# A change to a kernel

A Trainium2 kernel in raw Bass. Each change is traced through the code before it is run; then its result is given, and at the end why.

## The inputs

From the reference program:

~~~python
kernel_name = 'mk_gnn_ffn_d2_gnn_r16_f707b8'
~~~

The reference program's inputs, by name, type and shape:

~~~text
x: float32 [3125, 256]
src: int32 [100000]
dst: int32 [100000]
edge_attr_64: float32 [100000, 64]
L0_gnn_W1: float32 [320, 512]
L0_gnn_b1: float32 [512]
L0_gnn_W2: float32 [512, 256]
L0_gnn_b2: float32 [256]
L0_ffn_gate_w: float32 [256, 16]
L0_ffn_gate_b: float32 [16]
L0_ffn_w1: float32 [16, 256, 512]
L0_ffn_w2: float32 [16, 256, 512]
L0_ffn_w3: float32 [16, 512, 256]
L1_gnn_W: float32 [256, 256]
L1_gnn_b: float32 [256]
L1_ffn_attention_mask: float32 [8, 1, 1, 256]
L1_ffn_wr: float32 [256, 1]
L1_ffn_br: float32 [1]
L1_ffn_w1: float32 [256, 1024]
L1_ffn_b1: float32 [1024]
L1_ffn_w2: float32 [1024, 256]
L1_ffn_b2: float32 [256]
~~~

## The kernel

This version passes the check below. Parts that the changes do not touch are left out, as marked.

~~~python
from contextlib import ExitStack
import concourse.bass as bass
from concourse import mybir
ALU = mybir.AluOpType
ACT = mybir.ActivationFunctionType
AX = mybir.AxisListType
F32 = mybir.dt.float32
BF16 = mybir.dt.bfloat16
F16 = mybir.dt.float16
I32 = mybir.dt.int32
U32 = mybir.dt.uint32
N = 3125
NT = 25
D = 256
NE = 100000
E0 = 782
EL = NE - 127 * E0
EC = 784
CH = 782
SL = 1848
SLP = 1920
NSB = SLP // 128
NB8 = SL // 8
KT = 44
KR = 126
GE = 1024
NG = 98
NQ = NG + NT - 1
# ... lines 29 to 34 stand in the diff
NS = 64
SC = 1024
PADNODE = 4095
# ... lines 38 to 53 left out
HB = 28600
# ... lines 55 to 61 left out
PASSES = [list(range(0, 10)), list(range(10, 19)), list(range(19, 25))]
PAIRS = [[p[i:i + 2] for i in range(0, len(p), 2)] for p in PASSES]
ALL_PAIRS = [pr for p in PAIRS for pr in p]
# ... lines 65 to 73 stand in the diff
    def __call__(self, shape, dt=F32):
        n = 1
        for s in shape:
            n *= s
        words = n if dt not in (BF16, F16) else (n + 1) // 2
        assert self.at + words <= HB, (self.at, words)
        v = self.arena[:, self.at:self.at + words]
        self.at += words
        if dt in (BF16, F16):
            v = v.bitcast(dt)[:, 0:n]
        elif dt != F32:
            v = v.bitcast(dt)
        if len(shape) == 2:
            v = v.rearrange("p (a b) -> p a b", b=shape[1])
        elif len(shape) == 3:
            v = v.rearrange("p (a b c) -> p a b c", b=shape[1], c=shape[2])
        return v
class Lane:
    def __init__(self, e):
        self.e, self.got, self.n, self.at = e, {}, {}, None
    def wait_ge(self, sem, val):
        if val > self.got.get(sem.name, 0):
            self.e.wait_ge(sem, val)
            self.got[sem.name] = val
    def done(self, ins, sem):
        ins.then_inc(sem, 1)
        self.n[sem.name] = self.n.get(sem.name, 0) + 1
        self.at = (sem, self.n[sem.name])
        return self.at
    def hold(self):
        if self.at:
            self.wait_ge(*self.at)
def bc(ap, axis, n):
    v = ap.unsqueeze(axis)
    shape = list(v.shape)
    shape[axis] = n
    return v.broadcast_to(shape)
def row(v):
    return v.rearrange("(a n) -> a n", a=1)
# ... lines 113 to 124 left out
def program(nc, x, src, dst, attr, gW1, gb1, gW2, gb2, gate_w, gate_b, ew1, ew2, ew3,
            cW, cb, amask, wr, br, fw1, fb1, fw2, fb2, out):
    ctx = ExitStack()
    with ctx:
        def sb(name, shape, dt=F32):
            return ctx.enter_context(nc.sbuf_tensor(name, shape, dt))
# ... lines 131 to 134 left out
        PS = [ctx.enter_context(nc.psum_tensor(f"ps{i}", [128, 512], F32)) for i in range(8)]
        X = sb("X", [128, NT, D])
        XB = sb("XB", [128, NT, D])
        ident = sb("ident", [128, 128])
        iof = sb("iof", [128, 128])
        iop = sb("iop", [128, 1])
        tri = sb("tri", [128, 128])
        ones = sb("ones", [128, 128])
# ... lines 143 to 148 left out
        agg = wkb[:, 0:NT * 65].rearrange("p (t f) -> p t f", f=65)
# ... lines 150 to 175 left out
        iob4 = sb("iob4", [128, 128, 4], BF16)
# ... lines 177 to 182 left out
        notfirst = sb("notfirst", [128, NX, NT], BF16)
        upto = sb("upto", [128, 128], BF16)
        onesb = sb("onesb", [128, 128], BF16)
        io64f = sb("io64f", [128, NS])
        ones16 = sb("ones16", [128, 128], F16)
        padt = sb("padt", [1, 128], I32)
        gf = sb("gf", [128, 1], I32)
        gst = sb("gst", [128, 1])
        cf = sb("cf", [128, 7], I32)
        cst = sb("cst", [128, 7])
        ioc = sb("ioc", [128, 7])
        ioj = sb("ioj", [128, NSB])
# ... lines 195 to 203 stand in the diff
        slo = sb("slo", [128, EC], BF16)
        shi = sb("shi", [128, EC], BF16)
        cn = sb("cn", [128, NT])
        ei = sb("ei", [128, NS], I32)
        newx = sb("newx", [128, NS], I32)
        tok_out = sb("tok_out", [128, NS], U32)
        arena = sb("arena", [128, HB])
        xt_d = nc.dram_tensor("xt_scr", [NT * 128, D], F32).ap()
        y2_d = nc.dram_tensor("y2_scr", [NT * 256, D], F32).ap()
        a_d = nc.dram_tensor("a_scr", [SL * 75 * 128], F16).ap()
        xh_d = nc.dram_tensor("xh_scr", [NT * 128, D], F32).ap()
        x3_d = nc.dram_tensor("x3_scr", [NT * 128, D], F32).ap()
        y_d = nc.dram_tensor("y_scr", [NT * 128, 512], F16).ap()
        dc_d = nc.dram_tensor("dc_scr", [CH * 128], I32).ap()
# ... lines 218 to 242 stand in the diff
        Df = Cut(arena, ca.at + GE)([GE])
        oh = ca([DB * 2, 128, 4], BF16)
        ringb = ring.bitcast(BF16).rearrange("p a (r f two) -> p a r f two", two=2, f=64)
        r1b = r1.bitcast(BF16).rearrange("p a (r f two) -> p a r f two", two=2, f=64)
        ringf = ring.rearrange("p a (r f) -> p a r f", f=64)
        r1f = r1.rearrange("p a (r f) -> p a r f", f=64)
# ... lines 249 to 270 stand in the diff
        mx = ca([NT, 8])
        mi = ca([NT, 8], U32)
        HT = ca([2, 4, 512])
        mlp_end = ca.at
        ca = Cut(arena, mlp_end)
# ... lines 276 to 281 left out
        base = ca([NX])
        slot = ca([NT * 2])
        cmp = ca([NS, NX])
# ... lines 285 to 290 left out
        ca = Cut(arena, weights_at)
# ... lines 292 to 296 left out
        ca = Cut(arena)
        xsb = ca([4, D])
        xT = ca([2, D])
        hs = ca([HID])
        hid = ca([2, HID])
# ... lines 302 to 316 left out
        ca = Cut(arena)
# ... lines 318 to 327 left out
        ca = Cut(arena)
# ... lines 329 to 357 left out
        ld_gf, ld_cf, ld_src, ld_w0, ld_w1, ld_f, ld_cw, ld_x = (
            sem("ld_" + n) for n in ("gf", "cf", "src", "w0", "w1", "f", "cw", "x"))
        st_dp, st_dc, st_zero, ld_D, ld_DS = (sem(n) for n in ("st_dp", "st_dc", "st_zero", "ld_D", "ld_DS"))
# ... lines 361 to 372 left out
        g_iota = sem("g_iota")
        (a_seg, a_cry, a_sum, a_sq, a_rs0, a_xh0, a_xt, a_ct, a_ht, a_rs1, a_xh1, a_xt1, a_exp, a_cols, a_deg, a_cw, a_xT, a_silu, a_adj,
         a_rs2, a_xn, a_yh, a_ct2, a_rs3, a_xh3, a_xt3, a_h3, a_scl) = (sem("a_" + n) for n in (
            "seg", "cry", "sum", "sq", "rs0", "xh0", "xt", "ct", "ht", "rs1", "xh1", "xt1", "exp", "cols", "deg", "cw", "xT", "silu", "adj",
            "rs2", "xn", "yh", "ct2", "rs3", "xh3", "xt3", "h3", "scl"))
        (v_own, v_once, v_pad, v_goff, v_cmp, v_drel, v_r1, v_oh, v_lo, v_agg, v_ohl, v_x1, v_ag1, v_nm1, v_lg, v_ex,
         v_hid, v_yb, v_onehot, v_c2, v_ag2, v_nm2, v_yl, v_ev, v_x3, v_ag3, v_nm3, v_res, v_cnt3,
         v_y) = (sem("v_" + n) for n in (
# ... lines 381 to 389 stand in the diff
            cut0 = (NG - 1) * GE
            e.wait_ge(v_pad, 1)
            eng.dma_start(gf[1:NG - 1, :], dst[GE:cut0].rearrange("(g c) -> g c", c=GE)[:, 0:1],
                          allow_slow_non_contiguous=True).then_inc(ld_gf, 16)
            eng.dma_start(gf[NG - 1:NG, :], row(dst[cut0:cut0 + 1])).then_inc(ld_gf, 16)
            eng.dma_start(dp_d[0:cut0].rearrange("(p c) -> p c", c=GE),
                          dst[0:cut0].rearrange("(p c) -> p c", c=GE)).then_inc(st_dp, 16)
            eng.dma_start(row(dp_d[cut0 + PADS:NG * GE]), row(dst[cut0:NE])).then_inc(st_dp, 16)
            e.wait_ge(g_iota, 1)
            eng.dma_start(row(dp_d[cut0:cut0 + PADS]), neg1[:, :]).then_inc(st_dp, 16)
            e.wait_ge(v_pad, 2)
            for k in range(6):
                eng.dma_start(cf[:, k:k + 1], dst[k * 16384:(k + 1) * 16384].rearrange("(p c) -> p c", c=128)[:, 0:1],
                              allow_slow_non_contiguous=True).then_inc(ld_cf, 16)
# ... lines 404 to 425 stand in the diff
            eng.dma_start(cWn, cW.rearrange("(k p) n -> p k n", p=128)).then_inc(ld_cw, 16)
            for g in GROUPS:
                a, b = g[0], g[-1] + 1
                e.wait_ge(a_xh1, b)
                eng.dma_start(xt_d[a * 128:b * 128, :].rearrange("(t p) d -> p t d", p=128), XB[:, a:b, :]).then_inc(st_xt, 16)
            def expert_weights(i):
                s, m = i % NW, lane_slot(i)
                e.wait_ge(v_once, V_EI)
                e.wait_ge(v_once, V_SLOT)
                e.wait_ge(p_h2, i - NW + 1)
                fresh = eng.value_load(newx[0:1, m:m + 1], min_val=0, max_val=1)
                with eng.If(fresh):
                    r = eng.value_load(ei[0:1, m:m + 1], min_val=0, max_val=NX - 1)
                    eng.dma_start(W1[:, s, :, :], ev1[:, bass.ds(r * 2, 2), :]).then_inc(ld_e1[s], 16)
                    r = eng.value_load(ei[0:1, m:m + 1], min_val=0, max_val=NX - 1)
                    eng.dma_start(W2[:, s, :, :], ev2[:, bass.ds(r * 2, 2), :]).then_inc(ld_e2[s], 16)
# ... lines 442 to 444 left out
                e.wait_ge(p_y, i - NW + 1)
                e.wait_ge(p_once, P_IDS)
                fresh = eng.value_load(newx[0:1, m:m + 1], min_val=0, max_val=1)
                with eng.If(fresh):
                    r = eng.value_load(ei[0:1, m:m + 1], min_val=0, max_val=NX - 1)
                    eng.dma_start(W3[:, s, :, :], ev3[:, bass.ds(r * 4, 4), :]).then_inc(ld_e3[s], 16)
# ... lines 451 to 459 left out
            def adjacency(n, k):
# ... lines 461 to 464 left out
                e.wait_ge(p_deg, NCS)
                if o + AB0 >= NAB:
                    e.wait_ge(p_adj, SL // 4)
# ... lines 468 to 488 left out
            def pairs_in(g):
# ... lines 490 to 493 left out
                e.wait_ge(p_y, NS)
                e.wait_ge(p_adj, SL // 4)
# ... lines 496 to 523 left out
        def pool_program(eng):
            e = Lane(eng)
            def iota(ap, pattern, sem_, base=0, cm=0):
# ... lines 527 to 555 stand in the diff
                                   bass.IndirectOffsetOnAxis(ap=gpi[0:NQ, 0:1], axis=0)).then_inc(ld_D, 16)
            e.wait_ge(v_once, V_IDX)
            e.wait_ge(st_dc, 96)
            for into, frm in ((Dg, dc_d), (Sg, sc_d)):
                for k in range(NSB):
                    e.wait_ge(p_seg, 3 * (k + NSB * (into is Sg)))
                    eng.indirect_dma_start(into[:, k, :], None, frm.rearrange("(i c) -> i c", c=128),
                                           bass.IndirectOffsetOnAxis(ap=cidx[:, k:k + 1], axis=0)).then_inc(ld_DS, 16)
            def tokens(i):
                m = lane_slot(i)
                e.wait_ge(v_once, V_IDS)
                e.wait_ge(st_xt, 16 * NGR)
                e.wait_ge(p_xT, i - 3)
                eng.indirect_dma_start(xsb[:, i % 4, :], None, xt_d,
                                       bass.IndirectOffsetOnAxis(ap=tok_in[:, m:m + 1], axis=0)).then_inc(ld_xs[i % 4], 16)
# ... lines 571 to 580 left out
            for k in range(KT):
# ... lines 582 to 584 left out
                for i in range(NEV):
                    e.wait_ge(st_A[i], 16 * len(range(i, (SL + 15) // 16, NEV)))
                eng.indirect_dma_start(yv[0:KR, k, :], None, y_d[0:y_rows(k), :],
                                       bass.IndirectOffsetOnAxis(ap=yidx[0:KR, k:k + 1], axis=0)).then_inc(ld_yv[k % NYV], 16)
            def results(g):
                a, b = g[0], g[-1] + 1
                e.wait_ge(v_res, b)
                eng.dma_start(xh_d[a * 128:b * 128, :].rearrange("(t p) d -> p t d", p=128), XB[:, a:b, :]).then_inc(st_x3, 16)
                eng.dma_start(x3_d[a * 128:b * 128, :].rearrange("(t p) d -> p t d", p=128), X[:, a:b, :]).then_inc(st_x3, 16)
                f = min(b, NT - 1)
                if a < f:
                    eng.dma_start(out[a * 128:f * 128, :].rearrange("(t p) d -> p t d", p=128), X[:, a:f, :]).then_inc(st_out, 16)
                if b == NT:
                    eng.dma_start(out[(NT - 1) * 128:N, :], X[0:N - (NT - 1) * 128, NT - 1, :]).then_inc(st_out, 16)
            for pr in ALL_PAIRS:
                results(pr)
            def pull(r, into, frm, sem_):
                e.wait_ge(v_once, V_GID)
                e.wait_ge(st_x3, 16 * 2 * NP_)
                e.wait_ge(p_k, KT * len(PASSES))
                eng.indirect_dma_start(into[:, r, :], None, frm,
                                       bass.IndirectOffsetOnAxis(ap=gid[:, r:r + 1], axis=0)).then_inc(sem_, 16)
# ... lines 607 to 611 left out
            for r in range(NR):
                e.wait_ge(v_y, r + 1)
                e.wait_ge(v_once, V_SID)
                e.wait_ge(st_out, 16 * (NP_ + 1))
                eng.indirect_dma_start(
                    out, bass.IndirectOffsetOnAxis(ap=sid[:, r:r + 1], axis=0), x3g[:, r, :], None,
# ... lines 618 to 624 stand in the diff
            eng.dma_start(w1a, gW1[0:64, :]).then_inc(ld_w0, 16)
            eng.dma_start(w1b, gW1[64:320, :].rearrange("(k p) n -> p k n", p=128)).then_inc(ld_w0, 16)
            eng.dma_start(w2g, gW2.rearrange("(k p) n -> p k n", p=128)).then_inc(ld_w0, 16)
            eng.dma_start(b1g[:, :], gb1.rearrange("(c p) -> p c", p=128), allow_slow_non_contiguous=True).then_inc(ld_w0, 16)
            eng.dma_start(b2g[:, :], row(gb2).broadcast_to([128, D])).then_inc(ld_w0, 16)
            eng.dma_start(gw[:, :, :], gate_w.rearrange("(k p) n -> p k n", p=128)).then_inc(ld_w0, 16)
            eng.dma_start(gb[:, :], row(gate_b).broadcast_to([128, NX])).then_inc(ld_w0, 16)
            eng.dma_start(cbr[:, :], row(cb).broadcast_to([128, D])).then_inc(ld_w1, 16)
            eng.dma_start(wrr[:, :], wr.rearrange("d o -> o d").broadcast_to([128, D])).then_inc(ld_w1, 16)
# ... lines 634 to 652 stand in the diff
                    eng.activation(XB[:, t, :], X[:, t, :], ACT.Identity, scale=1.0 / D,
                                   accum_out=mv[:, t, 0:1]).then_inc(a_sum, 1)
                if 44 <= m < 44 + NT:
                    t = m - 44
                    e.wait_ge(v_once, V_NM0)
# ... lines 658 to 660 left out
                if m == 44 + NT:
                    e.wait_ge(a_sq, NT)
                    eng.activation(rs[:, :], mv[:, :, 1], ACT.Sqrt, bias=epsc[:, 0:1], scale=1.0 / D).then_inc(a_rs0, 1)
                if 84 <= m < 84 + NT:
                    e.wait_ge(v_once, V_SHIFT0)
# ... lines 666 to 668 left out
            def turned(gi):
                if gi < NGR:
                    n = 128 * len(GROUPS[gi])
                    e.wait_ge(p_tp, gi + 1)
                    e.wait_ge(p_hid, 4 * (gi - 1))
                    e.wait_ge(v_agg, gi + 1)
                    eng.activation(CT[0:64, gi % 2, 0:n], PS[7][0:64, 0:n], ACT.Identity).then_inc(a_ct, 1)
            def gate_in(gi, c):
                if 0 <= gi < NGR:
                    n = 128 * len(GROUPS[gi])
                    e.wait_ge(p_gt, 2 * gi + c + 1)
                    if gi:
                        e.wait_ge(p_gm, GROUPS[gi][0])
                    eng.activation(XT1[:, c, 0:n], PS[c][:, 0:n], ACT.Identity).then_inc(a_xt1, 1)
            turned(0)
            for gi in range(NGR + 2):
                if gi < NGR:
                    n = 128 * len(GROUPS[gi])
                    for c in range(4):
                        e.wait_ge(p_hid, 4 * gi + c + 1)
                        if gi > 1:
                            e.wait_ge(p_out, GROUPS[gi - 2][-1] + 1)
# ... lines 691 to 709 left out
            e.wait_ge(p_out, NT)
            e.wait_ge(p_hid, 4 * NGR)
            eng.dma_start(f1, fw1.rearrange("(k p) n -> p k n", p=128)).then_inc(ld_f, 16)
            eng.dma_start(f2, fw2.rearrange("(k p) n -> p k n", p=128)).then_inc(ld_f, 16)
            for h in range(2):
                to = (CB, BB)[h]
                for q in range(4):
                    n = min(512, SLP - 512 * q)
                    e.wait_ge(p_cols, 4 * h + q + 1)
                    eng.activation(to[:, 512 * q:512 * q + n], PS[4 + q % 2][:, 0:n], ACT.Identity).then_inc(a_cols, 1)
            e.wait_ge(p_once, P_CW)
            eng.activation(cWT[:, :, :], PS[7][:, :].rearrange("p (a b) -> p a b", b=256), ACT.Identity).then_inc(a_cw, 1)
            def tokens_turned(i):
                e.wait_ge(p_xT, i + 1)
# ... lines 724 to 736 left out
            for i in range(NS):
# ... lines 738 to 740 left out
                e.wait_ge(p_h1, i + 1)
# ... lines 742 to 744 left out
            e.wait_ge(v_once, V_DEG)
            eng.activation(dinv[:, :], dinv[:, :], ACT.Sqrt).then_inc(a_deg, 1)
            for gi, g in enumerate(COMB):
# ... lines 748 to 752 left out
                for t in g:
                    normalize(t, a_xn)
                    e.wait_ge(a_xn, t + 1)
                    e.wait_ge(p_y, NS)
                    e.wait_ge(p_h2, NS)
                    eng.activation(yhl[:, t, 0:256], XB[:, t, :], ACT.Identity, scale=YS).then_inc(a_yh, 1)
            for q, pr in enumerate(ALL_PAIRS):
                a, b, n = pr[0], pr[-1] + 1, 128 * len(pr)
                for t in pr:
                    e.wait_ge(v_ev, t + 1)
                    eng.activation(XB[:, t, :], XB[:, t, :], ACT.Identity, scale=dinv[:, t:t + 1]).then_inc(a_scl, 1)
# ... lines 764 to 766 left out
                eng.activation(CT2[:, q % 2, :, 0:n], PS[TBANK[q]][:, :].rearrange("p (c n) -> p c n", c=2)[:, :, 0:n],
                               ACT.Identity).then_inc(a_ct2, 1)
# ... lines 769 to 774 left out
            def selected_turned(gi):
                n = 128 * len(GROUPS3[gi])
                for c in range(2):
                    e.wait_ge(p_xt3, 2 * gi + c + 1)
                    e.wait_ge(p_h3, 8 * (gi - 1))
                    e.wait_ge(p_k, KT * len(PASSES))
                    eng.activation(XT3[:, gi % 2, c, 0:n], PS[c][:, 0:n], ACT.Identity).then_inc(a_xt3, 1)
# ... lines 782 to 792 left out
        def vector_program(eng):
            e = Lane(eng)
            def own(ins):
                e.done(ins, v_own)
# ... lines 797 to 805 left out
                e.done(eng.scalar_tensor_tensor(nm[:, a:b], mv[:, a:b, 0], -1.0, rs[:, a:b], ALU.mult, ALU.mult), sem_)
            e.done(eng.memset(gf[:, :], 0), v_pad)
# ... lines 808 to 831 stand in the diff
            own(eng.tensor_copy(gpi[0:NQ, :], gq[0:NQ, :]))
            e.done(eng.scalar_tensor_tensor(hp128[0:NQ, :], iop[0:NQ, :], 1.0, gq[0:NQ, :], ALU.mult, ALU.subtract), v_once)
            own(eng.tensor_scalar(tmp, PS[7][:, 0:NQ], -1.0, None, ALU.add))
            e.hold()
            e.done(eng.tensor_scalar(goff, tmp, 128.0, float(LASTROW), ALU.mult, ALU.min), v_goff)
            own(eng.tensor_tensor(hq, ioq, tmp, ALU.subtract))
            e.hold()
# ... lines 839 to 844 stand in the diff
            e.hold()
            own(eng.tensor_scalar(cf[:, :], cf[:, :], 2731, None, ALU.mult))
            e.hold()
# ... lines 848 to 918 stand in the diff
                    rest_one(k + 2)
                e.wait_ge(p_seg, k - DB + 2)
                e.done(eng.tensor_tensor(oh[:, 2 * s:2 * s + 4, :, :], bc(iob4[:, :, :], 1, 4),
                                         bc(drel[:, k:k + 2, :].rearrange("p k (g r) -> p (k g) r", r=4), 2, 128),
# ... lines 923 to 926 left out
                if k == 40:
                    e.wait_ge(a_sum, NT)
                    e.hold()
                    e.done(eng.tensor_scalar(nm[:, :], mv[:, :, 0], -1.0, None, ALU.mult), v_once)
                if k == 80:
                    e.wait_ge(a_rs0, 1)
                    e.hold()
# ... lines 934 to 949 stand in the diff
                e.hold()
                e.done(eng.tensor_tensor(agg[:, a:b, 0:64], agg[:, a:b, 0:64], bc(cn[:, a:b], 2, 64), ALU.mult), v_agg)
            for gi in range(NGR + 2):
                if 0 < gi <= NGR:
# ... lines 954 to 958 left out
                    for t in g:
                        e.wait_ge(p_out, t + 1)
# ... lines 961 to 965 left out
                if 0 <= gi - 2 < NGR:
                    g = GROUPS[gi - 2]
                    e.wait_ge(p_gm, g[-1] + 1)
# ... lines 969 to 976 left out
                if gi == 3:
                    e.wait_ge(ld_DS, 16 * 2 * NSB)
# ... lines 979 to 991 left out
            e.wait_ge(p_once, P_POS)
# ... lines 993 to 1155 left out
            for n in range(len(PASSES)):
# ... lines 1157 to 1160 left out
                e.wait_ge(p_k, KT * (n + 1))
# ... lines 1162 to 1175 left out
            own(eng.tensor_scalar(jk[:, 1:2], padc[:, :], -3.0e38, None, ALU.mult))
            def pads_last(ap):
# ... lines 1178 to 1184 stand in the diff
            e.done(eng.tensor_scalar(vv, wm, 0.0, 0.0, ALU.is_ge, ALU.add, accum_out=cnt3[:, 0:1]), v_cnt3)
            e.wait_ge(p_tot, 1)
            own(eng.tensor_scalar(one[:, 2:3], PS[5][:, 0:1], float(KEEP), None, ALU.is_lt))
            e.hold()
            own(eng.tensor_scalar(one[:, 0:1], one[:, 2:3], -2.0, 1.0, ALU.mult, ALU.add))
            own(eng.tensor_scalar(one[:, 1:2], one[:, 2:3], float(N - 2 * KEEP + 1), float(KEEP), ALU.mult, ALU.add))
# ... lines 1191 to 1217 left out
            e.wait_ge(p_once, P_TWO)
# ... lines 1219 to 1249 left out
            e.wait_ge(p_once, P_RID)
# ... lines 1251 to 1272 left out
                    e.done(eng.scalar_tensor_tensor(x3g[:, r, :], yz[:, r % 2, :], wg[:, r:r + 1], x3g[:, r, :],
                                                    ALU.mult, ALU.add), v_y)
# ... lines 1275 to 1306 stand in the diff
                    e.wait_ge(v_r1, k + 1)
                    eng.matmul(z[:, 0:64], hot, r1b[:, s, r, :, 1], start=False, stop=False)
                    e.wait_ge(ld_ring[m % RA], 16 * (m // RA + 1))
                    ins = eng.matmul(z[:, 0:64], hot, ringb[:, m % RA, r, :, 1], start=False, stop=(m == 0 and r == 7))
                if m:
# ... lines 1312 to 1317 stand in the diff
                for j, t in enumerate(tiles):
                    ins = eng.transpose(PS[bank][0:parts, j * 128:(j + 1) * 128], src_of(t), ident[:, :])
# ... lines 1320 to 1332 left out
            for gi in range(NGR + 2):
                if gi < NGR:
                    n, s = 128 * len(GROUPS[gi]), gi % 2
                    for c in range(4):
                        z = PS[3 + c % 2]
                        e.wait_ge(a_ht, 4 * gi + c - 1)
                        e.wait_ge(a_xt, GROUPS[gi][-1] + 1)
# ... lines 1340 to 1343 left out
                        eng.matmul(z[:, 0:n], w1a[:, c * 128:(c + 1) * 128], CT[0:64, s, 0:n], start=False,
                                   stop=True).then_inc(p_hid, 1)
                        if c == 1:
                            turned(gi + 1)
                if 0 < gi <= NGR:
                    g, s = GROUPS[gi - 1], (gi - 1) % 2
                    for j, t in enumerate(g):
# ... lines 1351 to 1355 left out
                        ins.then_inc(p_out, 1)
# ... lines 1357 to 1363 left out
                if 0 <= gi - 2 < NGR:
                    g = GROUPS[gi - 2]
                    e.wait_ge(v_lg, gi - 2)
                    for j, t in enumerate(g):
# ... lines 1368 to 1371 left out
                        ins.then_inc(p_gm, 1)
            e.wait_ge(v_once, V_M)
# ... lines 1374 to 1376 left out
            ins.then_inc(p_once, 1)
            e.wait_ge(v_once, V_COLS)
# ... lines 1379 to 1585 left out
~~~

## The check

Each version is built for the chip and then run in the instruction-level simulator with its race detector on. The run must end, and the outputs must be finite and agree with the reference within bounds. A version can fail by a data race, a semaphore race, a deadlock, NaN or inf, wrong values, a read of memory that it has not written, or a refusal by the build. The simulator fills memory that was never written with NaN and refuses most reads of bytes that still belong to an earlier tile.

## Change 1, to the kernel above

~~~diff
--- before.py
+++ after.py
@@ -29,6 +29,7 @@
 LASTROW = (NE - GE) // 8
 PADS = NG * GE - NE
 RA = 8
+G_ALL = 24
 DB = 6
 NX = 16
 HID = 512
@@ -65,9 +66,9 @@
 NP_ = len(ALL_PAIRS)
 TBANK = [7] * 10 + [7, 0, 1]
 OBANK = [3] * 5 + [6] * 5 + [6, 2, 7]
-(V_CST, V_STA, V_DF, V_IDX, V_NM0, V_SHIFT0, V_COLS, V_M, V_SLOT, V_SLOT1, V_SLOT2, V_EI, V_IDS, V_DEG, V_DINV, V_TWO, V_RID,
- V_GID, V_SID) = range(1, 20)
-P_STA, P_UB, P_POS, P_CW, P_IDS, P_TWO, P_RID = range(1, 8)
+(V_CST, V_STA, V_DF, V_IDX, V_CNT3, V_NM0, V_SHIFT0, V_COLS, V_M, V_SLOT, V_SLOT1, V_SLOT2, V_EI, V_IDS, V_DEG, V_DINV, V_TWO, V_RID,
+ V_GID, V_SID) = range(1, 21)
+P_STA, P_CNT, P_CNT3, P_ROW, P_POS, P_CW, P_IDS, P_TWO, P_RID = range(1, 10)
 class Cut:
     def __init__(self, arena, at=0):
         self.arena, self.at = arena, at
@@ -195,9 +196,9 @@
         us1 = sb("us1", [128, NSB])
         n75 = sb("n75", [128, NSB])
         cidx = sb("cidx", [128, NSB], U32)
-        m42 = sb("m42", [128, 42])
-        rmod = sb("rmod", [128, 1])
         nod = sb("nod", [128, KT])
+        spread = sb("spread", [128, KR])
+        cnt42 = sb("cnt42", [128, KT])
         yidx = sb("yidx", [128, KT], U32)
         tab = sb("tab", [128, 8, 15], I32)
         late = sb("late", [128, NR])
@@ -218,25 +219,23 @@
         sc_d = nc.dram_tensor("sc_scr", [CH * 128], I32).ap()
         dp_d = nc.dram_tensor("dp_scr", [NG * GE], I32).ap()
         ca = Cut(arena)
-        azf = ca([512])
-        early = ca.at
+        azf = ca([D])
         srci, s1, s2 = (ca([EC], I32) for _ in range(3))
-        big = ca([NT, NQ])
-        store = Cut(arena, early)([NQ, 65])
-        ca = Cut(arena, early + NQ * 65)
+        flags = ca([7, SLP], F16)
         ioq = ca([NQ])
         cmpg = ca([NQ])
         gq = ca([1])
         gpi = ca([1], U32)
         hp128 = ca([1])
         hq = ca([NQ])
+        hqi = ca([NQ], I32)
         keep = ca([NQ])
         goff = ca([NQ], I32)
-        qlast = ca([NT], I32)
+        tmp = ca([NQ])
+        sp2 = ca([KR])
+        carry = ca([2, 65])
         r1 = ca([DB, 512])
         drel = ca([NQ, 8], BF16)
-        tmp = ca([NQ])
-        ioh = ca([NT])
         ring = ca([RA, 512])
         lo = ca([DB, 8, 65], BF16)
         Di = Cut(arena, ca.at)([GE], I32)
@@ -249,22 +248,17 @@
         Dr = Df[0:NQ, :].rearrange("q (p r) -> q r p", r=8)
         attr_v = attr.rearrange("(a r) f -> a (r f)", r=8)
         TOP = HB - 3 * SLP
-        io16j = Cut(arena, TOP - SLP // 2)([SLP], F16)
-        assert ca.at <= TOP - SLP // 2
+        assert ca.at <= TOP
+        io16j = Cut(arena, TOP)([SLP], F16)
         ca = Cut(arena, TOP)
         Hg = ca([NSB, 128], I32)
         Dg = ca([NSB, 128], I32)
         Sg = ca([NSB, 128], I32)
-        carry = Cut(arena, TOP - SLP // 2)([2, 65])
-        cmpc = Cut(arena, TOP)([2, SLP], F16)
-        prod = Cut(arena, TOP + SLP)([SLP])
-        ub = Cut(arena, TOP + 2 * SLP)([SLP])
         Cf = Dg.bitcast(F32)
         Bf = Sg.bitcast(F32)
         ca = Cut(arena, 10240)
         cWn = ca([2, D])
         weights_at = ca.at
-        assert early + NQ * 65 <= weights_at
         CT = ca([2, 512])
         XT1 = ca([2, 512])
         lg = ca([NT, NX])
@@ -381,9 +375,9 @@
             "own", "once", "pad", "goff", "cmp", "drel", "r1", "oh", "lo", "agg", "ohl", "x1", "ag1", "nm1", "lg", "ex",
             "hid", "yb", "onehot", "c2", "ag2", "nm2", "yl", "ev", "x3", "ag3", "nm3", "res", "cnt3",
             "y"))
-        (p_once, p_drel, p_seg, p_deg, p_xt, p_tp, p_hid, p_out, p_gt, p_gm, p_xT, p_h1, p_h2, p_y, p_cmp,
+        (p_once, p_drel, p_seg, p_deg, p_xt, p_tp, p_hid, p_out, p_gt, p_gm, p_xT, p_h1, p_h2, p_y,
          p_cols, p_adj, p_k, p_t3, p_conv, p_tot, p_xt3, p_h3, p_y3) = (sem("p_" + n) for n in (
-            "once", "drel", "seg", "deg", "xt", "tp", "hid", "out", "gt", "gm", "xT", "h1", "h2", "y", "cmp",
+            "once", "drel", "seg", "deg", "xt", "tp", "hid", "out", "gt", "gm", "xT", "h1", "h2", "y",
             "cols", "adj", "k", "t3", "conv", "tot", "xt3", "h3", "y3"))
         def sync_program(eng):
             e = Lane(eng)
@@ -404,22 +398,13 @@
             eng.dma_start(cf[0:13, 6:7], dst[6 * 16384:6 * 16384 + 13 * 128].rearrange("(p c) -> p c", c=128)[:, 0:1],
                           allow_slow_non_contiguous=True).then_inc(ld_cf, 16)
             eng.dma_start(cf[13:14, 6:7], row(dst[781 * 128:781 * 128 + 1])).then_inc(ld_cf, 16)
-            e.wait_ge(v_pad, 3)
-            eng.dma_start(srci[0:127, 0:E0], src[0:127 * E0].rearrange("(p c) -> p c", c=E0)).then_inc(ld_src, 16)
-            eng.dma_start(srci[127:128, 0:EL], src[127 * E0:NE].rearrange("(p c) -> p c", c=EL)).then_inc(ld_src, 16)
-            cut1 = (CH - 1) * 128
-            for d_, s_ in ((dc_d, dst), (sc_d, src)):
-                eng.dma_start(d_[0:cut1].rearrange("(p c) -> p c", c=1408),
-                              s_[0:cut1].rearrange("(p c) -> p c", c=1408)).then_inc(st_dc, 16)
-                eng.dma_start(row(d_[cut1:NE]), row(s_[cut1:NE])).then_inc(st_dc, 16)
-                e.wait_ge(g_iota, 3)
-                eng.dma_start(row(d_[NE:CH * 128]), padt[:, 0:CH * 128 - NE]).then_inc(st_dc, 16)
             e.wait_ge(v_goff, 1)
             for k in range(NQ):
                 e.wait_ge(p_seg, k - RA + 1)
                 r = eng.value_load(goff[0:1, k:k + 1], min_val=0, max_val=LASTROW)
                 eng.dma_start(ring[:, k % RA, :], attr_v[bass.ds(r, 128), :]).then_inc(ld_ring[k % RA], 16)
                 if k == 40:
+                    e.wait_ge(g_iota, G_ALL)
                     for j in range(2):
                         eng.dma_start(y2_d[j * NT * 128 + N:(j + 1) * NT * 128, :], azf[0:NT * 128 - N, 0:D]).then_inc(st_zero, 16)
             e.wait_ge(v_agg, NGR)
@@ -527,29 +512,29 @@
                 eng.iota(ap, pattern=pattern, base=base, channel_multiplier=cm,
                          allow_small_or_imprecise_dtypes=True).then_inc(sem_, 1)
             eng.memset(neg1[:, :], -1).then_inc(g_iota, 1)
-            eng.memset(azf, 0.0).then_inc(g_iota, 1)
-            eng.memset(padt[:, :], PADNODE).then_inc(g_iota, 1)
-            iota(iof[:, :], [[1, 128]], g_iota)
             iota(iop[:, :], [[0, 1]], g_iota, cm=1)
             iota(ioq, [[1, NQ]], g_iota)
-            iota(ioh, [[1, NT]], g_iota)
+            iota(iof[:, :], [[1, 128]], g_iota)
             iota(ioc[:, :], [[128, 7]], g_iota, cm=1)
+            iota(io16j, [[1, SLP]], g_iota)
+            eng.memset(padt[:, :], PADNODE).then_inc(g_iota, 1)
+            iota(iob4[:, :, :], [[1, 128], [0, 4]], g_iota)
             iota(ioj[:, :], [[128, NSB]], g_iota, cm=1)
-            iota(io16j, [[1, SLP]], g_iota)
-            iota(m42[:, :], [[-3, 42]], g_iota, cm=1)
+            iota(nod[:, :], [[KR, KT]], g_iota, base=3, cm=1)
+            iota(spread[:, :], [[1, KR]], g_iota, cm=-3)
+            eng.memset(azf, 0.0).then_inc(g_iota, 1)
             iota(io16[:, :], [[1, NX]], g_iota)
             iota(io25[:, :], [[128, NT]], g_iota)
             iota(iob25[:, :], [[1, NT]], g_iota)
-            iota(iob4[:, :, :], [[1, 128], [0, 4]], g_iota)
             iota(iob2[:, :, :], [[1, 128], [0, 2]], g_iota)
             iota(io64[:, :], [[128, NS]], g_iota)
             iota(iop1[:, :], [[0, 1]], g_iota, base=1, cm=1)
             iota(iotk[:, :, :], [[1, NT], [NT, 2]], g_iota)
-            eng.memset(notfirst[:, :, :], 1.0).then_inc(g_iota, 1)
-            e.wait_ge(g_iota, 20)
+            eng.memset(notfirst[:, :, 1:NT], 1.0).then_inc(g_iota, 1)
             eng.memset(notfirst[:, :, 0:1], 0.0).then_inc(g_iota, 1)
             iota(tab[:, 7, :], [[1, 15]], g_iota, base=1)
             iota(late[:, :], [[128, NR]], g_iota, cm=1)
+            eng.memset(onesb[:, :], 1.0).then_inc(g_iota, 1)
             e.wait_ge(v_once, V_STA)
             e.wait_ge(st_dp, 48)
             eng.indirect_dma_start(Di[0:NQ, :], None, dp_d.rearrange("(g c) -> g c", c=GE),
@@ -618,7 +603,14 @@
                     bounds_check=N - 1, oob_is_err=False).then_inc(st_fin, 16)
         def scalar_program(eng):
             e = Lane(eng)
-            e.wait_ge(ld_cf, 128)
+            e.wait_ge(v_goff, 1)
+            cut1 = (CH - 1) * 128
+            for d_, s_ in ((dc_d, dst), (sc_d, src)):
+                eng.dma_start(d_[0:cut1].rearrange("(p c) -> p c", c=1408),
+                              s_[0:cut1].rearrange("(p c) -> p c", c=1408)).then_inc(st_dc, 16)
+                eng.dma_start(row(d_[cut1:NE]), row(s_[cut1:NE])).then_inc(st_dc, 16)
+                e.wait_ge(g_iota, 7)
+                eng.dma_start(row(d_[NE:CH * 128]), padt[:, 0:CH * 128 - NE]).then_inc(st_dc, 16)
             eng.dma_start(X[:, 0:NT - 1, :], x[0:(NT - 1) * 128, :].rearrange("(t p) d -> p t d", p=128)).then_inc(ld_x, 16)
             e.wait_ge(v_pad, 4)
             eng.dma_start(X[0:N - (NT - 1) * 128, NT - 1, :], x[(NT - 1) * 128:N, :]).then_inc(ld_x, 16)
@@ -634,19 +626,25 @@
             eng.dma_start(brr[:, :], br.rearrange("(a n) -> a n", a=1).broadcast_to([128, 1])).then_inc(ld_w1, 16)
             eng.dma_start(fb1c[:, :], fb1.rearrange("(c p) -> p c", p=128), allow_slow_non_contiguous=True).then_inc(ld_w1, 16)
             eng.dma_start(fb2r[:, :], row(fb2).broadcast_to([128, D])).then_inc(ld_w1, 16)
+            e.wait_ge(v_pad, 3)
+            eng.dma_start(srci[0:127, 0:E0], src[0:127 * E0].rearrange("(p c) -> p c", c=E0)).then_inc(ld_src, 16)
+            eng.dma_start(srci[127:128, 0:EL], src[127 * E0:NE].rearrange("(p c) -> p c", c=EL)).then_inc(ld_src, 16)
             def normalize(t, sem_):
                 eng.activation(XB[:, t, :], X[:, t, :], ACT.Identity, bias=nm[:, t:t + 1],
                                scale=rs[:, t:t + 1]).then_inc(sem_, 1)
             def x_turned(t):
                 e.wait_ge(p_xt, t + 1)
-                eng.activation(XB[:, t, :], PS[4 + t % 2][:, 0:256], ACT.Identity).then_inc(a_xt, 1)
-            e.wait_ge(v_once, V_IDX)
+                eng.activation(XB[:, t, :], PS[7][:, 0:256], ACT.Identity).then_inc(a_xt, 1)
+            e.wait_ge(v_goff, 2)
             for m in range(NQ):
+                window = eng.value_load(hqi[0:1, m:m + 1], min_val=0, max_val=NT - 1)
                 e.wait_ge(p_seg, m + 1)
                 if m + 1 < NQ:
-                    eng.activation(carry[:, m % 2, :], PS[m % 4][:, 0:65], ACT.Identity,
+                    eng.activation(carry[:, m % 2, :], PS[4 + m % 3][:, 0:65], ACT.Identity,
                                    scale=keep[:, m + 1:m + 2]).then_inc(a_cry, 1)
-                eng.activation(store[:, m, :], PS[m % 4][:, 0:65], ACT.Identity).then_inc(a_seg, 1)
+                e.wait_ge(a_seg, m)
+                eng.activation(agg[:, bass.ds(window, 1), :].rearrange("p a b -> p (a b)"), PS[4 + m % 3][:, 0:65],
+                               ACT.Identity).then_inc(a_seg, 1)
                 if 8 <= m < 8 + NT:
                     t = m - 8
                     e.wait_ge(ld_x, 32)
@@ -808,24 +806,24 @@
             e.done(eng.memset(cf[:, :], PADNODE), v_pad)
             e.done(eng.memset(srci[:, EL:EC], PADNODE), v_pad)
             e.done(eng.memset(X[:, NT - 1, :], 0.0), v_pad)
+            own(eng.memset(ones[:, :], 1.0))
             own(eng.memset(ones16[:, :], 1.0))
-            own(eng.memset(ones[:, :], 1.0))
             own(eng.memset(epsc[:, :], LNEPS))
-            e.wait_ge(g_iota, 21)
+            e.wait_ge(g_iota, 3)
+            e.wait_ge(ld_gf, 32)
+            e.hold()
+            own(eng.memset(gf[0:1, :], 0))
+            e.hold()
+            own(eng.tensor_scalar(gf[:, :], gf[:, :], 7, None, ALU.logical_shift_right))
+            e.hold()
+            own(eng.tensor_tensor(gst[:, :], gf[:, :], iop[:, :], ALU.add))
+            e.hold()
+            e.done(eng.tensor_scalar(cmpg[0:NG, :], ioq[0:NG, :], gst[0:NG, 0:1], None, ALU.is_ge), v_cmp)
+            e.wait_ge(g_iota, 4)
             own(eng.tensor_scalar(ident[:, :], iof[:, :], iop[:, 0:1], None, ALU.is_equal))
             own(eng.tensor_scalar(tri[:, :], iof[:, :], iop[:, 0:1], None, ALU.is_gt))
-            own(eng.memset(onesb[:, :], 1.0))
             own(eng.tensor_scalar(upto[:, :], iof[:, :], iop[:, 0:1], -1.0, ALU.is_le, ALU.mult))
             e.done(eng.tensor_scalar(padc[:, :], iop[:, :], float(N - (NT - 1) * 128), None, ALU.is_ge), v_once)
-            e.wait_ge(ld_gf, 32)
-            e.hold()
-            own(eng.memset(gf[0:1, :], 0))
-            e.hold()
-            own(eng.tensor_scalar(gf[:, :], gf[:, :], 7, None, ALU.logical_shift_right))
-            e.hold()
-            own(eng.tensor_tensor(gst[:, :], gf[:, :], iop[:, :], ALU.add))
-            e.hold()
-            e.done(eng.tensor_scalar(cmpg[0:NG, :], ioq[0:NG, :], gst[0:NG, 0:1], None, ALU.is_ge), v_cmp)
             e.wait_ge(p_once, P_STA)
             own(eng.tensor_scalar(gq[0:NQ, :], PS[6][0:NQ, 0:1], -1.0, None, ALU.add))
             e.hold()
@@ -839,6 +837,7 @@
             own(eng.tensor_scalar(hp128[0:NQ, :], hp128[0:NQ, :], 128.0, None, ALU.mult))
             own(eng.tensor_tensor(keep[:, 1:NQ], hq[:, 1:NQ], hq[:, 0:NQ - 1], ALU.is_equal))
             own(eng.memset(keep[:, 0:1], 0.0))
+            e.done(eng.tensor_copy(hqi, hq), v_goff)
             e.wait_ge(ld_cf, 128)
             e.hold()
             own(eng.memset(cf[0:1, 0:1], 0))
@@ -848,71 +847,53 @@
             own(eng.tensor_scalar(cf[:, :], cf[:, :], 13, None, ALU.logical_shift_right))
             e.hold()
             own(eng.tensor_tensor(cst[:, :], cf[:, :], ioc[:, :], ALU.add))
+            e.wait_ge(g_iota, 6)
             e.hold()
             for k in range(7):
-                e.wait_ge(p_cmp, k - 1)
-                e.done(eng.tensor_scalar(cmpc[:, k % 2, :], io16j, cst[:, k:k + 1], None, ALU.is_ge), v_cmp)
-            own(eng.tensor_tensor(big, bc(ioh, 2, NQ), bc(hq, 1, NT), ALU.is_ge))
-            e.hold()
-            own(eng.tensor_reduce(tmp[:, 0:NT], big, AX.X, ALU.add))
-            e.hold()
-            own(eng.tensor_scalar(qlast, tmp[:, 0:NT], -1.0, None, ALU.add))
-            ql = e.at
+                e.done(eng.tensor_scalar(flags[:, k, :], io16j, cst[:, k:k + 1], None, ALU.is_ge), v_cmp)
             e.wait_ge(ld_D, 16)
             e.done(eng.tensor_scalar(Df[0:NQ, :], Di[0:NQ, :], hp128[0:NQ, 0:1], None, ALU.subtract), v_once)
-            e.wait_ge(p_once, P_UB)
-            for q in range(4):
-                own(eng.tensor_tensor(ub[:, 480 * q:480 * q + 480], io16j[:, 480 * q:480 * q + 480], PS[q][:, 0:480], ALU.subtract))
-            own(eng.tensor_scalar(nod[:, 0:42], m42[:, :], 0.0, None, ALU.is_ge))
-            e.hold()
-            own(eng.scalar_tensor_tensor(nod[:, 0:42], m42[:, :], 2.0, nod[:, 0:42], ALU.is_le, ALU.mult))
-            e.hold()
-            own(eng.tensor_tensor(prod[:, 0:42], nod[:, 0:42], m42[:, :], ALU.mult))
-            e.hold()
-            own(eng.tensor_reduce(rmod[:, :], prod[:, 0:42], AX.X, ALU.add))
-            own(eng.tensor_copy(m42[:, :], nod[:, 0:42]))
-            e.hold()
-            own(eng.tensor_tensor(prod[:, 0:SL].rearrange("p (k s) -> p k s", s=42), ub[:, 0:SL].rearrange("p (k s) -> p k s", s=42),
-                                  bc(m42[:, :], 1, KT), ALU.mult))
-            e.hold()
-            own(eng.tensor_reduce(nod[:, :], prod[:, 0:SL].rearrange("p (k s) -> p k s", s=42), AX.X, ALU.add))
-            e.hold()
-            own(eng.tensor_scalar(nod[:, :], nod[:, :], 3.0, rmod[:, 0:1], ALU.mult, ALU.add))
-            e.hold()
-            own(eng.tensor_scalar(nod[:, :], nod[:, :], 3.0, float(NT * 128 - 1), ALU.add, ALU.min))
-            e.hold()
-            own(eng.tensor_copy(yidx[:, :], nod[:, :]))
-            own(eng.tensor_tensor(prod.rearrange("p (k s) -> p k s", s=128), ub.rearrange("p (k s) -> p k s", s=128),
-                                  bc(ident[:, :], 1, NSB), ALU.mult))
-            e.hold()
-            own(eng.tensor_reduce(us1[:, :], prod.rearrange("p (k s) -> p k s", s=128), AX.X, ALU.add))
-            e.hold()
-            own(eng.tensor_scalar(n75[:, :], us1[:, :], -75.0, -75.0, ALU.mult, ALU.add))
-            own(eng.tensor_tensor(us1[:, :], ioj[:, :], us1[:, :], ALU.subtract))
-            e.hold()
-            e.done(eng.tensor_scalar(cidx[:, :], us1[:, :], -1.0, None, ALU.add), v_once)
-            for hf in range(2):
-                e.wait_ge(p_drel, hf + 1)
-                e.done(eng.tensor_copy(drel[:, :, 4 * hf:4 * hf + 4],
-                                       PS[4 + hf][:, 0:4 * NQ].rearrange("p (r q) -> p q r", q=NQ)), v_drel)
-            e.wait_ge(ld_src, 32)
-            own(eng.tensor_scalar(s1, srci, 7, None, ALU.logical_shift_right))
-            own(eng.tensor_scalar(s2, srci, 127, None, ALU.bitwise_and))
-            e.hold()
-            own(eng.tensor_copy(slo[:, :], s2))
-            own(eng.tensor_copy(shi[:, :], s1))
             for s in range(DB):
                 own(eng.memset(lo[:, s, :, 64:65], 1.0))
+            def columns_one():
+                e.wait_ge(p_once, P_CNT)
+                own(eng.tensor_tensor(us1[:, :], PS[0][:, 0:NSB], ioj[:, :], ALU.subtract))
+                e.hold()
+                own(eng.tensor_scalar(n75[:, :], us1[:, :], 75.0, -75.0, ALU.mult, ALU.add))
+                e.done(eng.tensor_scalar(cidx[:, :], PS[0][:, 0:NSB], -1.0, None, ALU.add), v_once)
+            def counts_of_three():
+                e.wait_ge(g_iota, G_ALL)
+                own(eng.tensor_scalar(sp2, spread[:, :], 0.0, None, ALU.is_ge))
+                e.hold()
+                own(eng.scalar_tensor_tensor(spread[:, :], spread[:, :], 2.0, sp2, ALU.is_le, ALU.mult))
+                e.wait_ge(p_once, P_CNT3)
+                e.done(eng.tensor_copy(cnt42[0:42, :], PS[1][0:42, 0:KT]), v_once)
+            def rows_of_y():
+                e.wait_ge(p_once, P_ROW)
+                own(eng.scalar_tensor_tensor(nod[0:KR, :], PS[2][0:KR, 0:KT], -3.0, nod[0:KR, :], ALU.mult, ALU.add))
+                e.hold()
+                own(eng.tensor_scalar(yidx[0:KR, :], nod[0:KR, :], float(NT * 128 - 1), None, ALU.min))
+            def sources():
+                e.wait_ge(ld_src, 32)
+                own(eng.tensor_scalar(s1, srci, 7, None, ALU.logical_shift_right))
+                own(eng.tensor_scalar(s2, srci, 127, None, ALU.bitwise_and))
+                e.hold()
+                own(eng.tensor_copy(slo[:, :], s2))
+                own(eng.tensor_copy(shi[:, :], s1))
             def rest_one(k):
                 s, a = k % DB, k % RA
                 e.wait_ge(ld_ring[k % RA], 16 * (k // RA + 1))
                 e.wait_ge(ld_ring[(k + 1) % RA], 16 * ((k + 1) // RA + 1))
                 e.wait_ge(p_seg, k - DB + 2)
-                e.wait_ge(v_drel, 2)
                 e.done(eng.tensor_tensor(r1f[:, s:s + 2, :, :], ringf[:, a:a + 2, :, :], ringb[:, a:a + 2, :, :, 1],
                                          ALU.subtract), v_r1)
             rest_one(0)
-            qv = {}
+            for hf in range(2):
+                e.wait_ge(p_drel, hf + 1)
+                e.done(eng.tensor_copy(drel[:, :, 4 * hf:4 * hf + 4],
+                                       PS[4 + hf][:, 0:4 * NQ].rearrange("p (r q) -> p q r", q=NQ)), v_drel)
+            e.wait_ge(g_iota, 8)
+            e.wait_ge(v_drel, 2)
             for k in range(0, NQ, 2):
                 s = k % DB
                 if k + 2 < NQ:
@@ -934,16 +915,17 @@
                     own(eng.reciprocal(rs[:, :], rs[:, :]))
                     e.hold()
                     e.done(eng.tensor_tensor(nm[:, :], nm[:, :], rs[:, :], ALU.mult), v_once)
-                if k % 4 == 0 and k // 4 < NT:
-                    h = k // 4
-                    e.wait_ge(*ql)
-                    qv[h] = eng.value_load(qlast[0:1, h:h + 1], min_val=0, max_val=NQ - 1)
+                if k == 12:
+                    columns_one()
+                if k == 24:
+                    sources()
+                if k == 36:
+                    counts_of_three()
+                if k == 38:
+                    rows_of_y()
             e.wait_ge(a_seg, NQ)
             for g in GROUPS:
                 a, b = g[0], g[-1] + 1
-                for h in g:
-                    own(eng.tensor_copy(agg[:, h, :], store[:, bass.ds(qv[h], 1), :].rearrange("p a b -> p (a b)")))
-                e.hold()
                 own(eng.tensor_scalar(cn[:, a:b], agg[:, a:b, 64], 1.0, None, ALU.max))
                 e.hold()
                 own(eng.reciprocal(cn[:, a:b], cn[:, a:b]))
@@ -1178,7 +1160,7 @@
                 e.hold()
                 own(eng.scalar_tensor_tensor(ap[:, NT - 1:NT], ap[:, NT - 1:NT], jk[:, 0:1], jk[:, 1:2], ALU.mult, ALU.add))
             pads_last(wm)
-            e.wait_ge(g_iota, 23)
+            e.wait_ge(g_iota, G_ALL)
             for r in range(7):
                 own(eng.tensor_scalar(tab[:, r, :], tab[:, 7, :], SHIFTS[r], None, ALU.logical_shift_left))
             e.hold()
@@ -1275,32 +1257,43 @@
         def tensor_program(eng):
             e = Lane(eng)
             e.wait_ge(v_cmp, 1)
-            e.wait_ge(v_once, V_CST)
             eng.matmul(PS[6][0:NQ, 0:1], cmpg[0:NG, :], ones[0:NG, 0:1], start=True, stop=True)
             eng.matmul(PS[7][:, 0:NQ], ones[0:NG, :], cmpg[0:NG, :], start=True, stop=True).then_inc(p_once, 1)
-            for k in range(7):
-                e.wait_ge(v_cmp, k + 2)
-                for q in range(4):
-                    ins = eng.matmul(PS[q][:, 0:480], ones16[:, :], cmpc[:, k % 2, 480 * q:480 * q + 480],
-                                     start=(k == 0), stop=(k == 6))
-                ins.then_inc(p_cmp if k < 6 else p_once, 1)
             e.wait_ge(v_once, V_DF)
             for hf in range(2):
                 for r in range(4):
                     ins = eng.transpose(PS[4 + hf][:, r * NQ:(r + 1) * NQ], Dr[:, 4 * hf + r, :], ident[0:NQ, 0:NQ])
                 ins.then_inc(p_drel, 1)
+            def chunks_of_slots(m):
+                if m < 8:
+                    for k in range(2 * m, min(2 * m + 2, NSB)):
+                        for r in range(7):
+                            e.wait_ge(v_cmp, r + 2)
+                            ins = eng.matmul(PS[0][:, k:k + 1], flags[:, r, 128 * k:128 * k + 128], ones16[:, 0:1],
+                                             start=(k == 0 and r == 0), stop=(r == 6))
+                    if m == 7:
+                        ins.then_inc(p_once, 1)
+                elif 2 * (m - 8) < KT:
+                    for k in (2 * m - 16, 2 * m - 15):
+                        for r in range(7):
+                            ins = eng.matmul(PS[1][0:42, k:k + 1], flags[:, r, 42 * k:42 * k + 42], ones16[:, 0:1],
+                                             start=(k == 0 and r == 0), stop=(r == 6))
+                    if k == KT - 1:
+                        ins.then_inc(p_once, 1)
+                elif m == 38:
+                    e.wait_ge(v_once, V_CNT3)
+                    eng.matmul(PS[2][0:KR, 0:KT], spread[0:42, :], cnt42[0:42, :], start=True, stop=True).then_inc(p_once, 1)
             def x_turned(t):
                 e.wait_ge(a_xh0, t + 1)
-                e.wait_ge(a_xt, t - 1)
-                e.wait_ge(v_drel, 2)
-                eng.transpose(PS[4 + t % 2][:, 0:128], XB[:, t, 0:128], ident[:, :])
-                eng.transpose(PS[4 + t % 2][:, 128:256], XB[:, t, 128:256], ident[:, :]).then_inc(p_xt, 1)
-            e.wait_ge(v_once, V_IDX)
+                e.wait_ge(a_xt, t)
+                e.wait_ge(v_goff, 1)
+                eng.transpose(PS[7][:, 0:128], XB[:, t, 0:128], ident[:, :])
+                eng.transpose(PS[7][:, 128:256], XB[:, t, 128:256], ident[:, :]).then_inc(p_xt, 1)
             for m in range(NQ):
-                z, s, k = PS[m % 4], m % DB, m // 2
+                z, s, k = PS[4 + m % 3], m % DB, m // 2
                 e.wait_ge(v_lo, k + 1)
                 e.wait_ge(v_oh, k + 1)
-                e.wait_ge(a_seg, m - 3)
+                e.wait_ge(a_seg, m - 2)
                 for r in range(8):
                     hot = oh[:, 2 * s + r // 4, :, r % 4]
                     eng.matmul(z[:, 0:65], hot, lo[:, s, r, :], start=(r == 0), stop=False)
@@ -1312,6 +1305,7 @@
                     e.wait_ge(a_cry, m)
                     ins = eng.matmul(z[:, 0:65], ident[:, :], carry[:, (m - 1) % 2, :], start=False, stop=True)
                 ins.then_inc(p_seg, 1)
+                chunks_of_slots(m)
                 if XT_AT <= m < XT_AT + NT:
                     x_turned(m - XT_AT)
             def turn(bank, tiles, src_of, parts, sem_):
~~~

### Trace

1. The hunks, in order.
 - Constants: `G_ALL = 24`, V_CNT3 added as value 5, P_UB replaced by P_CNT, P_CNT3 and P_ROW.
 - Tiles: m42 and rmod go, spread and cnt42 come. In the arena, azf shrinks, `store` and `big` go, `flags`, hqi and sp2 come, carry moves, and io16j moves to TOP.
 - Semaphores: p_cmp goes.
 - Sync: the src and dc/sc DMAs leave, and a `g_iota` wait at k == 40 comes.
 - Pool: the iotas are reordered, and onesb becomes a Pool memset.
 - Scalar: takes the moved DMAs, and writes agg at a run-time window instead of store.
 - Vector: the 21-count wait is split into waits of 3, 4, 6, 8 and `G_ALL`. Counting moves into columns_one, counts_of_three, rows_of_y and sources.
 - Tensor: segment sums move to banks 4 to 6, transposes to bank 7, and slot counts to banks 0 to 2.

2. Pool counts, in code order: neg1 1, iop 2, ioq 3, iof 4, ioc 5, io16j 6, padt 7, iob4 8, ioj 9, nod 10, spread 11, azf 12, io16 13, io25 14, iob25 15, iob2 16, io64 17, iop1 18, iotk 19, notfirst 20 and 21, tab 22, late 23, onesb 24. G_ALL equals the number of increments, so that wait can be met. The notfirst writes are now `[:, :, 1:NT]` and `[:, :, 0:1]`, which are disjoint, so the dropped wait of 20 is not needed.

3. v_once order: padc 1, first hp128 2, Df 3, cidx at k == 12 4, cnt42 at k == 36 5, nm at k == 40 6, nm at k == 80 7. This matches V_CST, V_STA, V_DF, V_IDX, V_CNT3, V_NM0 and V_SHIFT0. p_once: statistics 1, m = 7 gives 2, k = 43 at m = 29 gives 3, m = 38 gives 4. These match too.

4. Does each Vector read of a Pool tile follow a large enough wait? `e.wait_ge(g_iota, 3)` precedes the gst read of iop (2) and the cmpg read of ioq (3). `e.wait_ge(g_iota, 4)` precedes ident, tri and upto, which read iof (4). All of these close.

5. Next is cst. The code runs `own(eng.tensor_tensor(cst[:, :], cf[:, :], ioc[:, :], ALU.add))` and only then `e.wait_ge(g_iota, 6)`. ioc is the fifth increment, and the largest `g_iota` value waited for by Vector at that point is 4. Before the change the 21-count wait stood far ahead of this line and covered it.

6. Could another wait order ioc? Between `e.wait_ge(g_iota, 4)` and cst, Vector waits on `P_STA` (from Tensor, which waited only on v_cmp 1), on `ld_cf` 128, and on its own holds. The ld_cf DMAs come from sync, whose visible `g_iota` wait is 1. None carries count 5. The Pool DMA behind ld_D is waited for only after cst. The lines of this stretch are all printed, so no hidden wait stands there. Nothing orders the ioc write by Pool with its read by Vector. The Trainium architecture page states that engines run in parallel and synchronize only through semaphores, so this is a race whatever the usual timing is. In time, the iota of 7 elements probably finishes long before the ld_cf DMAs, so stale or NaN values are unlikely and the finding is the missing order.

7. The io16j read into flags follows the wait of 6, and closes. The iob4 read for oh follows the wait of 8, and closes.

8. columns_one at k == 12 reads ioj (9), with `g_iota` waited for only to 8. The only other path is ld_D, a DMA that Pool issues after its iotas with no wait on g_iota. The skill's GPSIMD page says that consecutive Pool instructions are not a barrier between cores, so that path is weak at best. This is a second, likely race. nod (10) and spread (11) are read after `e.wait_ge(g_iota, G_ALL)` in counts_of_three, and close.

9. Can the loops lock? At k = 38 Vector waits for P_ROW, which Tensor gives at m = 38. That needs v_oh and v_lo at 20. The oh write stands above this block in iteration 38; the lo write is probably in the omitted lines 923 to 926, also above it. r1 for m = 39 at most comes from `rest_one(38)`. V_CNT3 is given at k = 36. a_seg must be 36, and Scalar at m ≤ 35 needs nothing from V_NM0, whose use starts at m = 44. P_CNT at k = 12 needs m = 7, whose inputs come from k = 6. P_CNT3 at k = 36 needs m = 29. No cycle appears.

10. Slot counts: columns of PS[0] share a bank, with start only at k = 0, r = 0. On the chip, that clears the bits of the bank, and each later column's first matmul overwrites, then adds. PS[1] with 42 rows touches two quadrants, always the same ones. On the chip, both are right by the `has_written` bits of the PSUM page. Chunks: 15 × 128 = 1920 and 44 × 42 = 1848, within SLP.

11. Values: old ub is j − count. So n75 = 75(count − j) − 75 and cidx = count − 1, as the new lines give. The old row is 3(42k + p//3 − count) + p%3 + 3 = 126k + p + 3 − 3·count. The new nod iota has step 126, base 3, and −3 × PS[2] added; spread selects f//3. They agree.

12. Banks: the window tile rotates over 4, 5 and 6 with `a_seg` at m − 2, so m = 3 reuses bank 4 after window 0 is stored. The carry read of the same bank is on Scalar before that store. drel reads of banks 4 and 5 precede lo, hence m = 0. Bank 7 in x_turned waits for `v_goff` 1, after the tmp read, and then a_xt at t. agg writes are serialized by `e.wait_ge(a_seg, m)`, so the last window of each node block wins.

13. Arena: azf 256, three EC tiles 2352, flags 6720 give 9328. Then 244 + 3 + 610 + 126 + 130 + 3072 + 488 + 4096 + 1560 reach 19657, and oh adds 3072 for 22729. TOP is 28600 − 5760 = 22840, so the assert holds with 111 words left. io16j lies over Hg only, not Dg or Sg. Whether Hg's first write follows flags is in lines left out.

14. Forecast: the first fault met is the unordered read of ioc by the cst add, which waits for 4 where ioc is count 5. It is certain to lack an order on every schedule. The ioj read at k == 12 is second and less certain. Arithmetic, space and progress close, so the race detector should report a data race.

Verdict before the run: it fails with a data race (chance of passing: 5 in 100).

### Result

The version failed with a data race.

~~~text
RaceCondition: Single-core race (core 0)
READ(ioc) without proper synchronization with prior op WRITE(ioc) which is Pool instruction #10, but this READ is only synchronized with Pool instructions through #9.
Prior Instruction I-7654 :  PL Iota out=[dt.float32@ioc_set:[[7, 128], [1, 7]]] pattern=[[128, 7]] base=0 channel_multiplier=1  update:S[g_iota]++1
Current Instruction I-13210 : DVE TensorTensor wait:S[v_own]>=19 out=[dt.float32@cst_set:[[7, 128], [1, 7]]] in=[dt.int32@cf_set:[[7, 128], [1, 7]], dt.float32@ioc_set:[[7, 128], [1, 7]]] op=AluOpType.add  update:S[v_own]++1
~~~

## Why change 1 failed

Another version passed the same check. Against the failing version:

~~~diff
--- before.py
+++ after.py
@@ -846,8 +846,8 @@
             e.hold()
             own(eng.tensor_scalar(cf[:, :], cf[:, :], 13, None, ALU.logical_shift_right))
             e.hold()
+            e.wait_ge(g_iota, 6)
             own(eng.tensor_tensor(cst[:, :], cf[:, :], ioc[:, :], ALU.add))
-            e.wait_ge(g_iota, 6)
             e.hold()
             for k in range(7):
                 e.done(eng.tensor_scalar(flags[:, k, :], io16j, cst[:, k:k + 1], None, ALU.is_ge), v_cmp)
@@ -856,13 +856,13 @@
             for s in range(DB):
                 own(eng.memset(lo[:, s, :, 64:65], 1.0))
             def columns_one():
+                e.wait_ge(g_iota, G_ALL)
                 e.wait_ge(p_once, P_CNT)
                 own(eng.tensor_tensor(us1[:, :], PS[0][:, 0:NSB], ioj[:, :], ALU.subtract))
                 e.hold()
                 own(eng.tensor_scalar(n75[:, :], us1[:, :], 75.0, -75.0, ALU.mult, ALU.add))
                 e.done(eng.tensor_scalar(cidx[:, :], PS[0][:, 0:NSB], -1.0, None, ALU.add), v_once)
             def counts_of_three():
-                e.wait_ge(g_iota, G_ALL)
                 own(eng.tensor_scalar(sp2, spread[:, :], 0.0, None, ALU.is_ge))
                 e.hold()
                 own(eng.scalar_tensor_tensor(spread[:, :], spread[:, :], 2.0, sp2, ALU.is_le, ALU.mult))
@@ -921,7 +921,7 @@
                     sources()
                 if k == 36:
                     counts_of_three()
-                if k == 38:
+                if k == 44:
                     rows_of_y()
             e.wait_ge(a_seg, NQ)
             for g in GROUPS:
@@ -1270,14 +1270,14 @@
                         for r in range(7):
                             e.wait_ge(v_cmp, r + 2)
                             ins = eng.matmul(PS[0][:, k:k + 1], flags[:, r, 128 * k:128 * k + 128], ones16[:, 0:1],
-                                             start=(k == 0 and r == 0), stop=(r == 6))
+                                             start=(k == 0 and r == 0), stop=(k == NSB - 1 and r == 6))
                     if m == 7:
                         ins.then_inc(p_once, 1)
                 elif 2 * (m - 8) < KT:
                     for k in (2 * m - 16, 2 * m - 15):
                         for r in range(7):
                             ins = eng.matmul(PS[1][0:42, k:k + 1], flags[:, r, 42 * k:42 * k + 42], ones16[:, 0:1],
-                                             start=(k == 0 and r == 0), stop=(r == 6))
+                                             start=(k == 0 and r == 0), stop=(k == KT - 1 and r == 6))
                     if k == KT - 1:
                         ins.then_inc(p_once, 1)
                 elif m == 38:
~~~

The rule that decides the case comes from the message and from the Trainium skill's architecture page: engines run in parallel, and only semaphores order them.

`iota(ioc[:, :], [[128, 7]], g_iota, cm=1)` is the fifth increment of `g_iota`, after neg1, iop, ioq and iof. Before the add that reads it, Vector has waited only as far as `e.wait_ge(g_iota, 4)`. The printed `e.wait_ge(g_iota, 6)` stands after that add. The waits on `P_STA` and `ld_cf` do not carry count 5.

The message says the same: the WRITE(ioc), I-7654, is Pool instruction #10, and the read, I-13210, is synchronized only through #9. By code order #9 is likely the iota of iof. In the kernel before the change, `e.wait_ge(g_iota, 21)` stood ahead of the same add, when ioc was increment 8.

Hunk 1 puts the wait of 6 before the add. Six covers five, so this cures the fault and does not merely silence the check. Hunk 2 puts `e.wait_ge(g_iota, G_ALL)` before the read of ioj, increment 9, which had been covered only to 8.

The missing order is real on a chip too: the architecture page calls unsynchronized access a real hazard, and wrong chunk starts could follow. Whether the small iota would in fact lose to the `ld_cf` loads is not run.

The trace in hindsight. The forecast was right, and by the reported cause. Steps 5 and 6 decided it: ioc is count 5, Vector's largest wait is 4, and no other wait carries it. The message confirms the pair.

Recounting gives the same numbers: 24 increments, 22729 arena words against a TOP of 22840, and m = 29 and m = 38 for the later P_ values. 

Step 8's second race, on ioj, is not run, because the first race ended the run. The passing version does not have it, since it waits for `G_ALL` at the top of `columns_one`.

Step 9 rested partly on left-out lines for the lo write. Step 13 left the first write of Hg open. Step 6's remark that the iota "probably finishes" early is a guess.

To carry over. When one large semaphore wait is split into smaller counts and the producers are reordered, number every producer in its new order. For each consumer, check that the largest count already waited for reaches its operand's number; a wait placed one line after the read does not protect it.
